# A change to a kernel

A Trainium2 kernel in Tile for eight cores. Each change is traced through the code before it is run; then its result is given, and at the end why.

## The inputs

From the reference program:

~~~python
kernel_name = 'mk_sandwich_d1_jaxref_r8_cef3d3'
~~~

The reference program's inputs, by name, type and shape, before any split over the cores:

~~~text
L0_attn_u: bfloat16 [16, 256, 128]
L0_attn_k: bfloat16 [128, 1024]
L0_attn_skip: bfloat16 [128]
L0_ffn_ew: bfloat16 [6, 3]
L0_ffn_act_w: bfloat16 [6]
L0_ffn_We: bfloat16 [20, 128, 128]
L0_ffn_be: bfloat16 [20, 128]
L0_ffn_Wq: bfloat16 [6, 128, 128]
L0_ffn_Wk: bfloat16 [6, 128, 128]
L0_ffn_Wv: bfloat16 [6, 128, 128]
L0_ffn_Wo: bfloat16 [6, 128, 128]
L0_ffn_ln_g: bfloat16 [128]
L0_ffn_ln_b: bfloat16 [128]
~~~

## The kernel

This version passes the check below.

~~~python
import numpy as np
from concourse import mybir
from concourse.masks import make_identity
F32 = mybir.dt.float32
BF = mybir.dt.bfloat16
F16 = mybir.dt.float16
AX = mybir.AxisListType
OP = mybir.AluOpType
AF = mybir.ActivationFunctionType
NL = 6
QSRC, KSRC, VSRC, EQ, EK, EV = [], [], [], [], [], []
_l = 0
for _c in range(NL):
    _n = min(_c + 1, 5)
    QSRC.append(_c - 1)
    KSRC.append(_c - _n)
    VSRC.append(_c - _n + _n // 2)
    EQ.append(_l + _n - 1)
    EK.append(_l)
    EV.append(_l + _n // 2)
    _l += _n
USED = sorted(set(EQ + EK + EV))
def input_shard_spec():
    return {"L0_attn_u": (("core_a", "core_b", "hbm"), None, None)}
def _tables():
    s = np.arange(128)[:, None].astype(np.float64)
    f = np.arange(128)[None, :].astype(np.float64)
    th = 2 * np.pi * (4 * f + 1) * s / 512.0
    fwd = np.concatenate([np.cos(th), np.sin(th)], axis=1)
    inv = np.concatenate([np.cos(th).T, np.sin(th).T], axis=1) / 128.0
    mask = np.zeros((128, 2))
    mask[(np.arange(128) // 16) % 2 == 0, 0] = 1.0
    mask[(np.arange(128) // 16) % 2 == 1, 1] = 1.0
    return (np.ascontiguousarray(fwd, dtype=np.float32), np.ascontiguousarray(inv, dtype=np.float32),
            np.ascontiguousarray(mask, dtype=np.float32))
def kernel(tc, ins, outs):
    nc = tc.nc
    out = outs[0]
    u, kin, skip = ins["L0_attn_u"], ins["L0_attn_k"], ins["L0_attn_skip"]
    V, S, G, PE = nc.vector, nc.scalar, nc.gpsimd, nc.tensor
    fwd_np, inv_np, mask_np = _tables()
    with (
        tc.sbuf_pool(name="const", bufs=1) as cp,
        tc.sbuf_pool(name="work", bufs=2) as wp,
        tc.psum_pool(name="ps", bufs=3) as pm,
        tc.psum_pool(name="pss", bufs=5) as pss,
    ):
        def ct(shape, dt, name):
            return cp.tile(shape, dt, name=name)
        def ps(dt=F32, n=512):
            return pm.tile([128, n], dt, name="m")
        ub = ct([128, 4, 128], BF, "ub")
        kb, skb = ct([128, 256], BF, "kb"), ct([1, 128], BF, "skb")
        fwd_d, inv_d, mask_d = (nc.inline_tensor(t, n) for t, n in ((fwd_np, "dft_fwd"), (inv_np, "dft_inv"), (mask_np, "head_mask")))
        fwd, inv = ct([128, 2, 128], F32, "fwd"), ct([128, 2, 128], F32, "inv")
        wqb, wkb, wvb, wob = (ct([128, NL, 128], BF, n) for n in ("wqb", "wkb", "wvb", "wob"))
        web = ct([128, 20, 128], BF, "web")
        sc_in = ct([128, 24], BF, "sc_in")
        mask = ct([128, 2], F32, "mask")
        beb = ct([20, 128], BF, "beb")
        gbc, bbc = ct([128, 128], BF, "gbc"), ct([128, 128], BF, "bbc")
        we = ins["L0_ffn_We"]
        nc.scalar.dma_start(out=kb[:], in_=kin[:, 0:256])
        nc.scalar.dma_start(out=skb[:], in_=skip.rearrange("(o d) -> o d", o=1))
        nc.sync.dma_start(out=ub[:], in_=u.rearrange("b (t p) d -> p (b t) d", p=128))
        nc.sync.dma_start(out=fwd[:], in_=fwd_d[:, :].rearrange("p (a b) -> p a b", a=2))
        nc.sync.dma_start(out=sc_in[:, 0:18], in_=ins["L0_ffn_ew"][:, :].rearrange("a b -> (a b)").partition_broadcast(128))
        nc.sync.dma_start(out=sc_in[:, 18:24], in_=ins["L0_ffn_act_w"][:].partition_broadcast(128))
        nc.sync.dma_start(out=web[:, 0:7, :], in_=we[0:7].rearrange("e d f -> d e f"))
        nc.sync.dma_start(out=wqb[:], in_=ins["L0_ffn_Wq"].rearrange("e d f -> d e f"))
        nc.sync.dma_start(out=wkb[:], in_=ins["L0_ffn_Wk"].rearrange("e d f -> d e f"))
        nc.sync.dma_start(out=inv[:], in_=inv_d[:, :].rearrange("p (a b) -> p a b", a=2))
        nc.sync.dma_start(out=wvb[:], in_=ins["L0_ffn_Wv"].rearrange("e d f -> d e f"))
        nc.sync.dma_start(out=beb[:], in_=ins["L0_ffn_be"][:, :])
        nc.sync.dma_start(out=mask[:], in_=mask_d[:, :])
        nc.sync.dma_start(out=wob[:], in_=ins["L0_ffn_Wo"].rearrange("e d f -> d e f"))
        nc.sync.dma_start(out=web[:, 8:20, :], in_=we[8:20].rearrange("e d f -> d e f"))
        nc.sync.dma_start(out=gbc[:], in_=ins["L0_ffn_ln_g"][:].partition_broadcast(128))
        nc.sync.dma_start(out=bbc[:], in_=ins["L0_ffn_ln_b"][:].partition_broadcast(128))
        ET = mybir.EngineType
        order = tc.manual_schedule(engines={ET.PE, ET.Activation, ET.DVE, ET.Pool})
        order.__enter__()
        nc.scalar.preload_act_table_set("natural_log_exp_and_others")
        id32, idb, idh = ct([128, 128], F32, "id32"), ct([128, 128], BF, "idb"), ct([128, 128], F16, "idh")
        warm = ct([128, 512], BF, "warm")
        V.memset(warm[:], 0.0)
        make_identity(nc, id32[:])
        eps, ones = ct([128, 2], F32, "eps"), ct([1, 128], F32, "ones")
        V.memset(eps[:, 0:1], 1e-5)
        V.memset(eps[:, 1:2], 1e-6)
        V.memset(ones[:], 1.0)
        vh = []
        for i in range(4):
            h = ct([128, 2, 8, 17], F16, f"vh{i}")
            V.memset(h[:, :, :, 16:17], 1.0)
            vh.append(h)
        def sps():
            return pss.tile([128, 2, 256], F32, name="s")
        def warm_up(n):
            for _ in range(n):
                PE.matmul(sps()[:], lhsT=warm[:, 0:128], rhs=warm[:], start=True, stop=True)
        warm_up(6)
        V.tensor_copy(idb[:], id32[:])
        V.tensor_copy(idh[:], id32[:])
        def stats(srcs):
            n = len(srcs)
            st = wp.tile([128, n, 6], F32, name="ln_st")
            mv = wp.tile([128, n, 2], F32, name="ln_mv")
            for i, s in enumerate(srcs):
                V.bn_stats(st[:, i, :], s)
                V.bn_aggr(mv[:, i, :], st[:, i, :])
            return mv
        def rstd_start(mv, i_eps, n):
            l = wp.tile([128, n], F32, name="rs_l")
            r = wp.tile([128, n], F32, name="rs_r")
            S.activation(l[:], mv[:, :, 1], AF.Ln, bias=eps[:, i_eps:i_eps + 1])
            S.activation(r[:], l[:], AF.Exp, scale=-0.5)
            return r
        def newton(mv, r, i_eps, n):
            v = wp.tile([128, n], F32, name="rs_v")
            a = wp.tile([128, n], F32, name="rs_a")
            r2 = wp.tile([128, n], F32, name="rs_r2")
            V.tensor_scalar(v[:], mv[:, :, 1], 1e-6 if i_eps else 1e-5, -0.5, OP.add, OP.mult)
            yield
            for i in range(n):
                V.scalar_tensor_tensor(a[:, i:i + 1], r[:, i:i + 1], v[:, i:i + 1], r[:, i:i + 1], OP.mult, OP.mult)
            yield
            for i in range(n):
                V.scalar_tensor_tensor(r2[:, i:i + 1], a[:, i:i + 1], 1.5, r[:, i:i + 1], OP.add, OP.mult)
            return r2
        skr = ct([1, 128], F32, "skr")
        kT = ct([128, 2, 128], F32, "kT")
        p = ps(BF, 1024)
        for t in range(2):
            PE.transpose(p[:, t * 128:(t + 1) * 128], kb[:, t * 128:(t + 1) * 128], idb[:])
        S.copy(kT[:].rearrange("p t d -> p (t d)"), p[:, 0:256])
        S.copy(skr[:], skb[:])
        kc, ks = sps(), sps()
        PE.matmul(ks[:, 0, :], lhsT=fwd[:, 1, :], rhs=kT[:], start=True, stop=True)
        PE.matmul(kc[:, 0, 128:256], lhsT=fwd[:, 0, :], rhs=kT[:, 1, :], start=True, stop=True)
        PE.matmul(kc[:, 0, 0:128], lhsT=fwd[:, 0, :], rhs=kT[:, 0, :], start=True, stop=False)
        PE.matmul(kc[:, 0, 0:128], lhsT=ones[:], rhs=skr[:], start=False, stop=True)
        kf = ct([128, 5, 128], F32, "kfilt")
        xn = ct([128, 2, 2, 128], F32, "xn")
        mv = stats([ub[:, 2 * b + t, :] for b in range(2) for t in range(2)])
        r = rstd_start(mv, 0, 4)
        va, ra, r2, nb = (wp.tile([128, 4], F32, name=f"ln1_{i}") for i in range(4))
        V.tensor_scalar(va[:], mv[:, :, 1], 1e-5, -0.5, OP.add, OP.mult)
        V.tensor_tensor(ra[:], r[:], r[:], OP.mult)
        V.tensor_tensor(ra[:], ra[:], va[:], OP.mult)
        V.scalar_tensor_tensor(r2[:], ra[:], 1.5, r[:], OP.add, OP.mult)
        V.scalar_tensor_tensor(nb[:], mv[:, :, 0], -1.0, r2[:], OP.mult, OP.mult)
        for i in range(4):
            b, t = divmod(i, 2)
            if t:
                S.activation(xn[:, t, b, :], ub[:, i, :], AF.Identity, scale=r2[:, i:i + 1], bias=nb[:, i:i + 1])
            else:
                V.tensor_scalar(xn[:, t, b, :], ub[:, i, :], mv[:, i, 0:1], r2[:, i:i + 1], OP.subtract, OP.mult)
        S.copy(kf[:, 0, :], kc[:, 0, 0:128])
        S.copy(kf[:, 1, :], ks[:, 0, 0:128])
        V.tensor_tensor(kf[:, 2, :], kc[:, 0, 128:256], kf[:, 1, :], OP.add)
        V.tensor_tensor(kf[:, 4, :], ks[:, 0, 128:256], kf[:, 0, :], OP.subtract)
        V.tensor_scalar(kf[:, 3, :], kf[:, 4, :], -1.0, None, OP.mult)
        sc = ct([128, 24], F32, "sc")
        G.tensor_copy(sc[:], sc_in[:])
        ew = sc[:, 0:18].rearrange("p (c j) -> p c j", j=3)
        sq, so = ct([128, NL], F32, "sq"), ct([128, NL], F32, "so")
        G.tensor_tensor(sq[:], ew[:, :, 0], ew[:, :, 1], OP.mult)
        G.tensor_scalar(sq[:], sq[:], 0.25, None, OP.mult)
        G.tensor_tensor(so[:], ew[:, :, 2], sc[:, 18:24], OP.mult)
        weT = ct([128, len(USED), 128], BF, "weT")
        wix = {e: i for i, e in enumerate(USED)}
        Aq, Akv = ct([128, NL, 128], F32, "Aq"), ct([128, NL, 2, 128], F32, "Akv")
        Ak, Av = Akv[:, :, 0, :], Akv[:, :, 1, :]
        Bn, Wo = ct([128, NL, 128], F32, "Bn"), ct([128, NL, 128], F32, "Wo")
        def we_transpose(i0, n):
            p = ps(BF, 1024)
            for j, e in enumerate(USED[i0:i0 + n]):
                PE.transpose(p[:, j * 128:(j + 1) * 128], web[:, e, :], idb[:])
            return lambda: S.copy(weT[:, i0:i0 + n, :].rearrange("p a b -> p (a b)"), p[:, 0:128 * n])
        def composite(c):
            p = ps()
            for j, (e, w) in enumerate(((EQ[c], wqb), (EK[c], wkb), (EV[c], wvb))):
                PE.matmul(p[:, j * 128:(j + 1) * 128], lhsT=weT[:, wix[e], :], rhs=w[:, c, :], start=True, stop=True)
            def evac():
                S.copy(Akv[:, c, :, :].rearrange("p a b -> p (a b)"), p[:, 128:384])
                S.activation(Aq[:, c, :], p[:, 0:128], AF.Identity, scale=sq[:, c:c + 1])
            return evac
        def bn_weight(c):
            G.tensor_scalar(Bn[:, c, :], web[:, EQ[c], :], ew[:, c, 0:1], None, OP.mult)
        def wo_weight(c):
            G.tensor_scalar(Wo[:, c, :], wob[:, c, :], so[:, c:c + 1], None, OP.mult)
        for c in range(3):
            bn_weight(c)
        we_transpose(0, 7)()
        xc, xs = sps(), sps()
        for x, i in ((xc, 0), (xs, 1)):
            PE.matmul(x[:], lhsT=fwd[:, i, :], rhs=xn[:], start=True, stop=True)
        x0 = ct([128, 2, 256], F32, "x0")
        S.copy(x0[:, 0, :], xc[:, 0, :])
        S.copy(x0[:, 1, :], xs[:, 0, :])
        def kbc(i, n):
            return kf[:, i, :].unsqueeze(1).to_broadcast([128, n, 128])
        def v4(x):
            return x[:].rearrange("p t (b d) -> p (t b) d", b=2)
        pr = [ct([128, 2, 2, 128], F32, f"pr{i}") for i in range(4)]
        qx = [ct([128, 2, 128], F32, f"qx{i}") for i in range(4)]
        for i, x, f in ((0, 0, 2), (2, 0, 4), (1, 1, 3)):
            G.tensor_tensor(qx[i][:], x0[:, x, :].rearrange("p (b d) -> p b d", b=2), kbc(f, 2), OP.mult)
        for i, x, f in ((0, xc, 0), (2, xc, 1), (1, xs, 1), (3, xs, 0)):
            V.tensor_tensor(pr[i][:].rearrange("p t b d -> p (t b) d"), v4(x), kbc(f, 4), OP.mult)
        V.tensor_tensor(qx[3][:], xs[:, 0, :].rearrange("p (b d) -> p b d", b=2), kbc(2, 2), OP.mult)
        pa, pb = ct([128, 2, 2, 128], F32, "pa"), ct([128, 2, 2, 128], F32, "pb")
        for b in range(2):
            V.tensor_tensor(pa[:, :, b, :], pr[0][:, :, b, :], pr[1][:, :, b, :], OP.subtract)
            V.tensor_tensor(pb[:, :, b, :], pr[2][:, :, b, :], pr[3][:, :, b, :], OP.add)
        evacs = [composite(c) for c in range(3)]
        yp = {(b, 1): sps()[:, 0, 0:128] for b in range(2)}
        for n, (i, x) in enumerate(((0, 0), (1, 2), (0, 1))):
            for b in range(2):
                PE.matmul(yp[b, 1], lhsT=inv[:, i, :], rhs=qx[x][:, b, :], start=n == 0, stop=False)
        for b in range(2):
            PE.matmul(yp[b, 1], lhsT=inv[:, 1, :], rhs=qx[3][:, b, :], start=False, stop=False)
            for i, x in ((0, pa), (1, pb)):
                PE.matmul(yp[b, 1], lhsT=inv[:, i, :], rhs=x[:, 1, b, :], start=False, stop=i == 1)
            yp[b, 0] = sps()[:, 0, 0:128]
            for i, x in ((0, pa), (1, pb)):
                PE.matmul(yp[b, 0], lhsT=inv[:, i, :], rhs=x[:, 0, b, :], start=i == 0, stop=i == 1)
        for e in evacs:
            e()
        p = ps(BF, 1024)
        PE.transpose(p[:, 0:20], beb[:], idb[0:20, 0:20])
        beT = ct([128, 20], BF, "beT")
        S.copy(beT[:], p[:, 0:20])
        pbias = ps()
        for c in range(NL):
            PE.matmul(pbias[:, c:c + 1], lhsT=wqb[:, c, :], rhs=beT[:, EQ[c]:EQ[c] + 1], start=True, stop=True)
            PE.matmul(pbias[:, 8 + c:9 + c], lhsT=wvb[:, c, :], rhs=beT[:, EV[c]:EV[c] + 1], start=True, stop=True)
        bq, bv, bn = ct([128, NL], F32, "bq"), ct([128, NL], F32, "bv"), ct([128, NL], F32, "bn")
        be0 = ct([128, NL], F32, "be0")
        for c in range(NL):
            G.tensor_scalar(be0[:, c:c + 1], beT[:, EQ[c]:EQ[c] + 1], ew[:, c, 0:1], None, OP.mult)
        for c in range(NL):
            wo_weight(c)
        for c in range(3, NL):
            bn_weight(c)
        x1, nn = ct([128, 4, 128], F32, "x1"), ct([128, 4, 128], F32, "nn")
        nT = {c: ct([128, 4, 128], F32, f"nT{c + 1}") for c in range(-1, NL)}
        def residual(b):
            mv = stats([yp[b, 1], yp[b, 0]])
            r = rstd_start(mv, 0, 2)
            yc = wp.tile([128, 2, 128], F32, name="yc")
            for t in range(2):
                V.tensor_scalar(yc[:, t, :], yp[b, t], mv[:, 1 - t, 0:1], None, OP.subtract)
            yield
            r = yield from newton(mv, r, 0, 2)
            yield
            for t in range(2):
                V.scalar_tensor_tensor(x1[:, 2 * b + t, :], yc[:, t, :], r[:, 1 - t:2 - t], ub[:, 2 * b + t, :], OP.mult, OP.add)
            yield
            mv = stats([x1[:, 2 * b + t, :] for t in range(2)])
            yield
            r = rstd_start(mv, 0, 2)
            r = yield from newton(mv, r, 0, 2)
            yield
            p = ps()
            for t in range(2):
                V.tensor_scalar(nn[:, 2 * b + t, :], x1[:, 2 * b + t, :], mv[:, t, 0:1], r[:, t:t + 1], OP.subtract, OP.mult)
                PE.transpose(p[:, t * 128:(t + 1) * 128], nn[:, 2 * b + t, :], id32[:])
            S.copy(nT[-1][:, 2 * b:2 * b + 2, :].rearrange("p t d -> p (t d)"), p[:, 0:256])
        def steps(g, n):
            for _ in range(n):
                next(g, None)
        bat = [residual(0), residual(1)]
        steps(bat[0], 4)
        V.tensor_tensor(bq[:], pbias[:, 0:NL], sq[:], OP.mult)
        V.tensor_copy(bv[:], pbias[:, 8:8 + NL])
        for _ in range(6):
            steps(bat[0], 1)
            steps(bat[1], 1)
        steps(bat[0], 9)
        kms, vls, cur, state = {}, {}, {}, {}
        def key_proj(c, b):
            p = ps()
            PE.matmul(p[:, 0:256], lhsT=Ak[:, c, :], rhs=nT[KSRC[c]][:, 2 * b:2 * b + 2, :], start=True, stop=True)
            state["k", c, b] = p
        def key_evac(c, b):
            kf = wp.tile([128, 256], F32, name="kf")
            S.copy(kf[:], state["k", c, b][:, 0:256])
            m = wp.tile([128, 2, 256], F32, name="km", bufs=4)
            for e in range(2):
                G.tensor_scalar(m[:, e, :], kf[:], mask[:, e:e + 1], None, OP.mult)
            kms[c, b] = m
        def key_direct(c, b):
            m = wp.tile([128, 2, 256], F32, name="km", bufs=4)
            p = state["k", c, b]
            V.tensor_scalar(m[:, 0, :], p[:, 0:256], mask[:, 0:1], None, OP.mult)
            S.activation(m[:, 1, :], p[:, 0:256], AF.Identity, scale=mask[:, 1:2])
            kms[c, b] = m
        def val_proj(c, b):
            p = ps()
            for kt in range(2):
                PE.matmul(p[:, kt * 128:(kt + 1) * 128], lhsT=nT[VSRC[c]][:, 2 * b + kt, :], rhs=Av[:, c, :], start=True, stop=True)
            state["v", c, b] = p
        def val_evac(c, b):
            vf_ = wp.tile([128, 256], F32, name="vf_")
            S.copy(vf_[:], state["v", c, b][:, 0:256])
            v4 = vf_[:].rearrange("p (s h d) -> p s h d", s=2, h=8)
            hi = vh[(2 * c + b) % 4]
            lo = wp.tile([128, 2, 8, 16], F16, name="vl", bufs=4)
            for kt in range(2):
                G.tensor_copy(hi[:, kt, :, 0:16], v4[:, kt, :, :])
                G.tensor_tensor(lo[:, kt, :, :], v4[:, kt, :, :], hi[:, kt, :, 0:16], OP.subtract)
            vls[c, b] = (hi, lo)
        def query(t):
            c, s = divmod(t, 4)
            p = ps()
            PE.matmul(p[:, 0:128], lhsT=Aq[:, c, :], rhs=nT[c - 1][:, s, :], start=True, stop=True)
            state[t] = {"qp": p}
        def query_evac(t):
            qT = wp.tile([128, 128], F32, name="qT", bufs=3)
            S.activation(qT[:], state[t]["qp"][:, 0:128], AF.Identity, bias=bq[:, t // 4:t // 4 + 1])
            state[t]["q"] = qT
        def scores(t):
            c, s = divmod(t, 4)
            st, m = state[t], kms[c, s // 2]
            st["s"] = []
            for i in range(4):
                r = slice(32 * i, 32 * i + 32)
                x = pss.tile([128, 2, 256], F32, name="s")
                PE.matmul(x[:], lhsT=st["q"][r, :], rhs=m[r, :, :], start=True, stop=True)
                st["s"].append(x)
            st["mx"] = wp.tile([128, 4, 2], F32, name="mx", bufs=4)
            st["p"] = wp.tile([128, 8, 256], F16, name="pt", bufs=3)
            st["pT"] = wp.tile([128, 16, 128], F16, name="pT", bufs=3)
        def rowmax(t, i):
            st = state[t]
            V.tensor_reduce(st["mx"][:, i, :], st["s"][i][:], AX.X, OP.max, negate=True)
        def expo(t, i):
            st = state[t]
            for e in range(2):
                S.activation(st["p"][:, 2 * i + e, :], st["s"][i][:, e, :], AF.Exp, bias=st["mx"][:, i, e:e + 1])
        def ptr(t, g):
            st = state[t]
            p = ps(F16, 1024)
            for j in range(8):
                h, kt = 4 * g + j // 2, j % 2
                PE.transpose(p[:, j * 128:(j + 1) * 128], st["p"][:, h, kt * 128:(kt + 1) * 128], idh[:])
            st["tp", g] = p
        def pevac(t, g):
            st = state[t]
            V.tensor_copy(st["pT"][:, 8 * g:8 * g + 8, :].rearrange("p a b -> p (a b)"), st["tp", g][:])
        def attnv(t, g):
            c, s = divmod(t, 4)
            st = state[t]
            hi, lo = vls[c, s // 2]
            if g == 0:
                st["av"] = ps()
            av = st["av"][:, 0:136].rearrange("p (h d) -> p h d", h=8)
            for h in range(4 * g, 4 * g + 4):
                for kt in range(2):
                    w = st["pT"][:, 2 * h + kt, :]
                    PE.matmul(av[:, h, :], lhsT=w, rhs=hi[:, kt, h, :], start=kt == 0, stop=False, skip_group_check=True)
                    PE.matmul(av[:, h, 0:16], lhsT=w, rhs=lo[:, kt, h, :], start=False, stop=kt == 1, skip_group_check=True)
        def norm(t):
            st = state[t]
            av = st["av"][:, 0:136].rearrange("p (h d) -> p h d", h=8)
            rs = wp.tile([128, 8, 1], F32, name="rs")
            V.reciprocal(rs[:], av[:, :, 16:17])
            cx = wp.tile([128, 8, 16], F32, name="cx")
            V.tensor_tensor(cx[:], av[:, :, 0:16], rs[:].to_broadcast([128, 8, 16]), OP.mult)
            st["cx"] = cx
        def ctxt(t):
            st = state[t]
            p = ps()
            PE.transpose(p[:, 0:128], st["cx"][:].rearrange("p h d -> p (h d)"), id32[:])
            st["cp"] = p
        def ctxt_evac(t):
            cT = wp.tile([128, 128], F32, name="cT")
            S.copy(cT[:], state[t]["cp"][:, 0:128])
            state[t]["cT"] = cT
        def node(t):
            c, s = divmod(t, 4)
            p = ps()
            cT = state[t]["cT"]
            if c < NL - 1:
                PE.matmul(p[:, 0:128], lhsT=Bn[:, c, :], rhs=nT[c - 1][:, s, :], start=True, stop=False)
                PE.matmul(p[:, 0:128], lhsT=Wo[:, c, :], rhs=cT[:], start=False, stop=True)
            else:
                PE.matmul(p[:, 0:128], lhsT=bn_rep[:], rhs=id32[:], start=True, stop=False)
                PE.matmul(p[:, 0:128], lhsT=nT[c - 1][:, s, :], rhs=Bn[:, c, :], start=False, stop=False)
                PE.matmul(p[:, 0:128], lhsT=cT[:], rhs=Wo[:, c, :], start=False, stop=True)
            state[t]["np"] = p
        def node_evac(t):
            c, s = divmod(t, 4)
            if c < NL - 1:
                V.tensor_scalar(nT[c][:, s, :], state[t]["np"][:, 0:128], bn[:, c:c + 1], None, OP.add)
            elif s < 3:
                S.copy(nT[c][:, s, :], state[t]["np"][:, 0:128])
        NT = 4 * NL
        key_proj(0, 0)
        key_direct(0, 0)
        query(0)
        query_evac(0)
        steps(bat[1], 2)
        scores(0)
        we_evac = we_transpose(7, len(USED) - 7)
        we_evac()
        steps(bat[1], 9)
        val_proj(0, 0)
        val_evac(0, 0)
        query(1)
        query_evac(1)
        for i in range(4):
            rowmax(0, i)
            expo(0, i)
        key_proj(0, 1)
        key_evac(0, 1)
        pbn = ps()
        for c in range(NL):
            PE.matmul(pbn[:, c:c + 1], lhsT=Wo[:, c, :], rhs=bv[:, c:c + 1], start=True, stop=True)
        ptr(0, 0)
        V.tensor_tensor(bn[:], pbn[:, 0:NL], be0[:], OP.add)
        pevac(0, 0)
        bn_rep = ct([128, 128], F32, "bn_rep")
        G.tensor_copy(bn_rep[:], bn[:, NL - 1:NL].to_broadcast([128, 128]))
        todo = []
        for t in range(NT):
            nxt, prev = t + 1 < NT, t > 0
            if nxt:
                scores(t + 1)
                rowmax(t + 1, 0)
            for f in todo:
                f()
            todo = []
            if prev:
                ctxt(t - 1)
                ctxt_evac(t - 1)
            if t + 2 < NT:
                query(t + 2)
                query_evac(t + 2)
            ptr(t, 1)
            if nxt:
                rowmax(t + 1, 1)
                expo(t + 1, 0)
                expo(t + 1, 1)
            pevac(t, 1)
            if prev:
                node(t - 1)
            if nxt:
                rowmax(t + 1, 2)
            if prev:
                node_evac(t - 1)
            if nxt:
                rowmax(t + 1, 3)
            if t % 2 == 1 and (t + 3) // 2 < 2 * NL:
                cb = divmod((t + 3) // 2, 2)
                key_proj(*cb)
                todo.append(lambda cb=cb: key_evac(*cb))
            elif t % 2 == 0 and t // 2 + 1 < 2 * NL:
                cb = divmod(t // 2 + 1, 2)
                val_proj(*cb)
                todo.append(lambda cb=cb: val_evac(*cb))
            attnv(t, 0)
            attnv(t, 1)
            norm(t)
            if t < 3:
                todo.append(composite(3 + t))
            if nxt:
                expo(t + 1, 2)
                ptr(t + 1, 0)
                pevac(t + 1, 0)
                expo(t + 1, 3)
        ctxt(NT - 1)
        ctxt_evac(NT - 1)
        node(NT - 1)
        node_evac(NT - 1)
        order.__exit__(None, None, None)
        pieces = tuple((i, 1) for i in range(4))
        fins = [ct([128, n, 128], BF, f"fin{i}") for i, (s0, n) in enumerate(pieces)]
        every = [ct([128, 8, n * 128], BF, f"every{i}") for i, (s0, n) in enumerate(pieces)]
        for i, (s0, n) in enumerate(pieces):
            for s in range(s0, s0 + n):
                src = nT[NL - 1][:, s, :] if s < 3 else state[NT - 1]["np"][:, 0:128]
                mv = stats([src])
                r = rstd_start(mv, 1, 1)
                a = wp.tile([128, 128], F32, name="fa")
                V.scalar_tensor_tensor(a[:], src, mv[:, 0, 0:1], gbc[:], OP.subtract, OP.mult)
                V.scalar_tensor_tensor(a[:], a[:], r[:], bbc[:], OP.mult, OP.add)
                mv = stats([a[:]])
                r = rstd_start(mv, 0, 1)
                V.tensor_scalar(a[:], a[:], mv[:, 0, 0:1], None, OP.subtract)
                V.scalar_tensor_tensor(fins[i][:, s - s0, :], a[:], r[:], x1[:, s, :], OP.mult, OP.add)
        ov = out.rearrange("(r b) (t p) d -> p r b t d", r=8, p=128)
        with tc.collective(replica_groups=[list(range(8))], shared_outs=[e[:] for e in every], sems=4) as cc:
            incs = []
            for i in range(4):
                incs.append(cc.remote_dma_broadcast_einops(every[i][:], fins[i][:].rearrange("p s d -> p (s d)"),
                                                           remote_sem=cc.sems[i], repeat="R p f -> S p R f"))
            for i in range(4):
                cc.wait_inc(cc.sems[i], incs[i], acquire=[every[i][:]])
        for i in range(4):
            nc.sync.dma_start(out=ov[:, :, i // 2, i % 2, :], in_=every[i][:])
~~~

## The check

Each version is built for the chip and then run in the instruction-level simulator with its race detector on. The run must end, and the outputs must be finite and agree with the reference within bounds. A version can fail by a data race, a semaphore race, a deadlock, NaN or inf, wrong values, a read of memory that it has not written, or a refusal by the build. The simulator fills memory that was never written with NaN and refuses most reads of bytes that still belong to an earlier tile. Tile gives a tile its slot at its first write; tiles of one tag take their slots in the order in which the code first writes them, while other ready work may be reordered; a deadlock over slots is found when the kernel is built.

## Change 1, to the kernel above

~~~diff
--- before.py
+++ after.py
@@ -108,6 +108,7 @@
             mv = wp.tile([128, n, 2], F32, name="ln_mv")
             for i, s in enumerate(srcs):
                 V.bn_stats(st[:, i, :], s)
+            for i in range(n):
                 V.bn_aggr(mv[:, i, :], st[:, i, :])
             return mv
         def rstd_start(mv, i_eps, n):
@@ -122,11 +123,11 @@
             r2 = wp.tile([128, n], F32, name="rs_r2")
             V.tensor_scalar(v[:], mv[:, :, 1], 1e-6 if i_eps else 1e-5, -0.5, OP.add, OP.mult)
             yield
-            for i in range(n):
-                V.scalar_tensor_tensor(a[:, i:i + 1], r[:, i:i + 1], v[:, i:i + 1], r[:, i:i + 1], OP.mult, OP.mult)
-            yield
-            for i in range(n):
-                V.scalar_tensor_tensor(r2[:, i:i + 1], a[:, i:i + 1], 1.5, r[:, i:i + 1], OP.add, OP.mult)
+            V.tensor_tensor(a[:], r[:], r[:], OP.mult)
+            yield
+            V.tensor_tensor(a[:], a[:], v[:], OP.mult)
+            yield
+            V.scalar_tensor_tensor(r2[:], a[:], 1.5, r[:], OP.add, OP.mult)
             return r2
         skr = ct([1, 128], F32, "skr")
         kT = ct([128, 2, 128], F32, "kT")
@@ -144,20 +145,16 @@
         xn = ct([128, 2, 2, 128], F32, "xn")
         mv = stats([ub[:, 2 * b + t, :] for b in range(2) for t in range(2)])
         r = rstd_start(mv, 0, 4)
-        va, ra, r2, nb = (wp.tile([128, 4], F32, name=f"ln1_{i}") for i in range(4))
+        va, ra, r2 = (wp.tile([128, 4], F32, name=f"ln1_{i}") for i in range(3))
         V.tensor_scalar(va[:], mv[:, :, 1], 1e-5, -0.5, OP.add, OP.mult)
         V.tensor_tensor(ra[:], r[:], r[:], OP.mult)
         V.tensor_tensor(ra[:], ra[:], va[:], OP.mult)
         V.scalar_tensor_tensor(r2[:], ra[:], 1.5, r[:], OP.add, OP.mult)
-        V.scalar_tensor_tensor(nb[:], mv[:, :, 0], -1.0, r2[:], OP.mult, OP.mult)
-        for i in range(4):
+        S.copy(kf[:, 1, :], ks[:, 0, 0:128])
+        S.copy(kf[:, 0, :], kc[:, 0, 0:128])
+        for i in (0, 2, 1, 3):
             b, t = divmod(i, 2)
-            if t:
-                S.activation(xn[:, t, b, :], ub[:, i, :], AF.Identity, scale=r2[:, i:i + 1], bias=nb[:, i:i + 1])
-            else:
-                V.tensor_scalar(xn[:, t, b, :], ub[:, i, :], mv[:, i, 0:1], r2[:, i:i + 1], OP.subtract, OP.mult)
-        S.copy(kf[:, 0, :], kc[:, 0, 0:128])
-        S.copy(kf[:, 1, :], ks[:, 0, 0:128])
+            (G if i == 3 else V).tensor_scalar(xn[:, t, b, :], ub[:, i, :], mv[:, i, 0:1], r2[:, i:i + 1], OP.subtract, OP.mult)
         V.tensor_tensor(kf[:, 2, :], kc[:, 0, 128:256], kf[:, 1, :], OP.add)
         V.tensor_tensor(kf[:, 4, :], ks[:, 0, 128:256], kf[:, 0, :], OP.subtract)
         V.tensor_scalar(kf[:, 3, :], kf[:, 4, :], -1.0, None, OP.mult)
@@ -190,31 +187,37 @@
             G.tensor_scalar(Bn[:, c, :], web[:, EQ[c], :], ew[:, c, 0:1], None, OP.mult)
         def wo_weight(c):
             G.tensor_scalar(Wo[:, c, :], wob[:, c, :], so[:, c:c + 1], None, OP.mult)
-        for c in range(3):
-            bn_weight(c)
-        we_transpose(0, 7)()
         xc, xs = sps(), sps()
-        for x, i in ((xc, 0), (xs, 1)):
-            PE.matmul(x[:], lhsT=fwd[:, i, :], rhs=xn[:], start=True, stop=True)
+        for t in range(2):
+            for x, i in ((xc, 0), (xs, 1)):
+                PE.matmul(x[:, t, :], lhsT=fwd[:, i, :], rhs=xn[:, t, :, :], start=True, stop=True)
         x0 = ct([128, 2, 256], F32, "x0")
         S.copy(x0[:, 0, :], xc[:, 0, :])
         S.copy(x0[:, 1, :], xs[:, 0, :])
+        we_transpose(0, 7)()
         def kbc(i, n):
             return kf[:, i, :].unsqueeze(1).to_broadcast([128, n, 128])
         def v4(x):
             return x[:].rearrange("p t (b d) -> p (t b) d", b=2)
         pr = [ct([128, 2, 2, 128], F32, f"pr{i}") for i in range(4)]
         qx = [ct([128, 2, 128], F32, f"qx{i}") for i in range(4)]
-        for i, x, f in ((0, 0, 2), (2, 0, 4), (1, 1, 3)):
+        for i, x, f in ((0, 0, 2), (2, 0, 4), (1, 1, 3), (3, 1, 2)):
             G.tensor_tensor(qx[i][:], x0[:, x, :].rearrange("p (b d) -> p b d", b=2), kbc(f, 2), OP.mult)
         for i, x, f in ((0, xc, 0), (2, xc, 1), (1, xs, 1), (3, xs, 0)):
             V.tensor_tensor(pr[i][:].rearrange("p t b d -> p (t b) d"), v4(x), kbc(f, 4), OP.mult)
-        V.tensor_tensor(qx[3][:], xs[:, 0, :].rearrange("p (b d) -> p b d", b=2), kbc(2, 2), OP.mult)
         pa, pb = ct([128, 2, 2, 128], F32, "pa"), ct([128, 2, 2, 128], F32, "pb")
-        for b in range(2):
-            V.tensor_tensor(pa[:, :, b, :], pr[0][:, :, b, :], pr[1][:, :, b, :], OP.subtract)
-            V.tensor_tensor(pb[:, :, b, :], pr[2][:, :, b, :], pr[3][:, :, b, :], OP.add)
+        for b, E in ((0, V), (1, G)):
+            E.tensor_tensor(pa[:, :, b, :], pr[0][:, :, b, :], pr[1][:, :, b, :], OP.subtract)
+            E.tensor_tensor(pb[:, :, b, :], pr[2][:, :, b, :], pr[3][:, :, b, :], OP.add)
         evacs = [composite(c) for c in range(3)]
+        p = ps(BF, 1024)
+        PE.transpose(p[:, 0:20], beb[:], idb[0:20, 0:20])
+        beT = ct([128, 20], BF, "beT")
+        for e in evacs:
+            e()
+        S.copy(beT[:], p[:, 0:20])
+        bq, bv, bn = ct([128, NL], F32, "bq"), ct([128, NL], F32, "bv"), ct([128, NL], F32, "bn")
+        be0 = ct([128, NL], F32, "be0")
         yp = {(b, 1): sps()[:, 0, 0:128] for b in range(2)}
         for n, (i, x) in enumerate(((0, 0), (1, 2), (0, 1))):
             for b in range(2):
@@ -226,23 +229,17 @@
             yp[b, 0] = sps()[:, 0, 0:128]
             for i, x in ((0, pa), (1, pb)):
                 PE.matmul(yp[b, 0], lhsT=inv[:, i, :], rhs=x[:, 0, b, :], start=i == 0, stop=i == 1)
-        for e in evacs:
-            e()
-        p = ps(BF, 1024)
-        PE.transpose(p[:, 0:20], beb[:], idb[0:20, 0:20])
-        beT = ct([128, 20], BF, "beT")
-        S.copy(beT[:], p[:, 0:20])
         pbias = ps()
         for c in range(NL):
             PE.matmul(pbias[:, c:c + 1], lhsT=wqb[:, c, :], rhs=beT[:, EQ[c]:EQ[c] + 1], start=True, stop=True)
             PE.matmul(pbias[:, 8 + c:9 + c], lhsT=wvb[:, c, :], rhs=beT[:, EV[c]:EV[c] + 1], start=True, stop=True)
-        bq, bv, bn = ct([128, NL], F32, "bq"), ct([128, NL], F32, "bv"), ct([128, NL], F32, "bn")
-        be0 = ct([128, NL], F32, "be0")
+        we_evac = we_transpose(7, len(USED) - 7)
+        warm_up(10)
         for c in range(NL):
             G.tensor_scalar(be0[:, c:c + 1], beT[:, EQ[c]:EQ[c] + 1], ew[:, c, 0:1], None, OP.mult)
         for c in range(NL):
             wo_weight(c)
-        for c in range(3, NL):
+        for c in range(NL):
             bn_weight(c)
         x1, nn = ct([128, 4, 128], F32, "x1"), ct([128, 4, 128], F32, "nn")
         nT = {c: ct([128, 4, 128], F32, f"nT{c + 1}") for c in range(-1, NL)}
@@ -272,13 +269,14 @@
             for _ in range(n):
                 next(g, None)
         bat = [residual(0), residual(1)]
-        steps(bat[0], 4)
+        steps(bat[0], 1)
+        we_evac()
+        steps(bat[0], 3)
         V.tensor_tensor(bq[:], pbias[:, 0:NL], sq[:], OP.mult)
         V.tensor_copy(bv[:], pbias[:, 8:8 + NL])
-        for _ in range(6):
+        for _ in range(12):
             steps(bat[0], 1)
             steps(bat[1], 1)
-        steps(bat[0], 9)
         kms, vls, cur, state = {}, {}, {}, {}
         def key_proj(c, b):
             p = ps()
@@ -335,7 +333,11 @@
             st["pT"] = wp.tile([128, 16, 128], F16, name="pT", bufs=3)
         def rowmax(t, i):
             st = state[t]
-            V.tensor_reduce(st["mx"][:, i, :], st["s"][i][:], AX.X, OP.max, negate=True)
+            if i:
+                V.tensor_reduce(st["mx"][:, i, :], st["s"][i][:], AX.X, OP.max, negate=True)
+                return
+            for e in range(2):
+                V.tensor_reduce(st["mx"][:, i, e:e + 1], st["s"][i][:, e, :], AX.X, OP.max, negate=True)
         def expo(t, i):
             st = state[t]
             for e in range(2):
@@ -394,23 +396,38 @@
         def node_evac(t):
             c, s = divmod(t, 4)
             if c < NL - 1:
-                V.tensor_scalar(nT[c][:, s, :], state[t]["np"][:, 0:128], bn[:, c:c + 1], None, OP.add)
+                S.activation(nT[c][:, s, :], state[t]["np"][:, 0:128], AF.Identity, bias=bn[:, c:c + 1])
             elif s < 3:
                 S.copy(nT[c][:, s, :], state[t]["np"][:, 0:128])
         NT = 4 * NL
+        fins = [ct([128, 128], BF, f"fin{i}") for i in range(4)]
+        every = [ct([128, 8, 128], BF, f"every{i}") for i in range(4)]
+        def tail(s):
+            E = G if s < 3 else V
+            src = nT[NL - 1][:, s, :] if s < 3 else state[NT - 1]["np"][:, 0:128]
+            a = wp.tile([128, 128], F32, name="fa", bufs=4)
+            mv = stats([src])
+            r = rstd_start(mv, 1, 1)
+            E.scalar_tensor_tensor(a[:], src, mv[:, 0, 0:1], gbc[:], OP.subtract, OP.mult)
+            yield
+            E.scalar_tensor_tensor(a[:], a[:], r[:], bbc[:], OP.mult, OP.add)
+            yield
+            mv = stats([a[:]])
+            r = rstd_start(mv, 0, 1)
+            yield
+            E.tensor_scalar(a[:], a[:], mv[:, 0, 0:1], None, OP.subtract)
+            E.scalar_tensor_tensor(fins[s][:], a[:], r[:], x1[:, s, :], OP.mult, OP.add)
+        tails = [tail(s) for s in range(4)]
         key_proj(0, 0)
         key_direct(0, 0)
         query(0)
         query_evac(0)
-        steps(bat[1], 2)
-        scores(0)
-        we_evac = we_transpose(7, len(USED) - 7)
-        we_evac()
-        steps(bat[1], 9)
         val_proj(0, 0)
         val_evac(0, 0)
         query(1)
         query_evac(1)
+        scores(0)
+        steps(bat[1], 20)
         for i in range(4):
             rowmax(0, i)
             expo(0, i)
@@ -461,8 +478,15 @@
                 cb = divmod(t // 2 + 1, 2)
                 val_proj(*cb)
                 todo.append(lambda cb=cb: val_evac(*cb))
+            if not nxt:
+                steps(tails[1], 1)
+                steps(tails[0], 1)
+                steps(tails[2], 1)
             attnv(t, 0)
             attnv(t, 1)
+            if not nxt:
+                steps(tails[1], 1)
+                steps(tails[2], 1)
             norm(t)
             if t < 3:
                 todo.append(composite(3 + t))
@@ -471,31 +495,24 @@
                 ptr(t + 1, 0)
                 pevac(t + 1, 0)
                 expo(t + 1, 3)
+            if t == NT - 3:
+                steps(tails[0], 2)
+            if t == NT - 2:
+                steps(tails[0], 1)
+                steps(tails[1], 2)
         ctxt(NT - 1)
         ctxt_evac(NT - 1)
+        steps(tails[1], 1)
+        steps(tails[2], 1)
         node(NT - 1)
-        node_evac(NT - 1)
+        steps(tails[2], 1)
+        steps(tails[3], 9)
         order.__exit__(None, None, None)
-        pieces = tuple((i, 1) for i in range(4))
-        fins = [ct([128, n, 128], BF, f"fin{i}") for i, (s0, n) in enumerate(pieces)]
-        every = [ct([128, 8, n * 128], BF, f"every{i}") for i, (s0, n) in enumerate(pieces)]
-        for i, (s0, n) in enumerate(pieces):
-            for s in range(s0, s0 + n):
-                src = nT[NL - 1][:, s, :] if s < 3 else state[NT - 1]["np"][:, 0:128]
-                mv = stats([src])
-                r = rstd_start(mv, 1, 1)
-                a = wp.tile([128, 128], F32, name="fa")
-                V.scalar_tensor_tensor(a[:], src, mv[:, 0, 0:1], gbc[:], OP.subtract, OP.mult)
-                V.scalar_tensor_tensor(a[:], a[:], r[:], bbc[:], OP.mult, OP.add)
-                mv = stats([a[:]])
-                r = rstd_start(mv, 0, 1)
-                V.tensor_scalar(a[:], a[:], mv[:, 0, 0:1], None, OP.subtract)
-                V.scalar_tensor_tensor(fins[i][:, s - s0, :], a[:], r[:], x1[:, s, :], OP.mult, OP.add)
         ov = out.rearrange("(r b) (t p) d -> p r b t d", r=8, p=128)
         with tc.collective(replica_groups=[list(range(8))], shared_outs=[e[:] for e in every], sems=4) as cc:
             incs = []
             for i in range(4):
-                incs.append(cc.remote_dma_broadcast_einops(every[i][:], fins[i][:].rearrange("p s d -> p (s d)"),
+                incs.append(cc.remote_dma_broadcast_einops(every[i][:], fins[i][:],
                                                            remote_sem=cc.sems[i], repeat="R p f -> S p R f"))
             for i in range(4):
                 cc.wait_inc(cc.sems[i], incs[i], acquire=[every[i][:]])
~~~

### Trace

**Step 1. Hunks in order.**
- `stats`: all `bn_stats`, then all `bn_aggr`; tags `ln_st`, `ln_mv` (2 slots).
- `newton`: whole-width ops on `rs_a`, one more yield.
- LN1: `nb` gone; `xn` made by V, and by G for i=3; `kf` copies moved ahead.
- `xc`/`xs`: four matmuls by `t`; `we_transpose(0, 7)` moved after `x0`; c<3 `bn_weight` moved later.
- `qx[3]` on G from `x0`; `pa`/`pb` for b=1 on G.
- `beT` transpose before the evacuations, `yp` after them; `we_transpose(7, ...)` and `warm_up(10)` after `pbias`.
- Residual stepping: 1, evac, 3, then 12 pairs.
- `rowmax` i=0 split; `node_evac` for c<5 on S.
- `tail(s)` generators, `fa` with 4 slots, stepped in and after the loop; `fins` become 2-D.
- Prologue reordered; collective source `fins[i][:]`.

**Step 2. stats and newton.** Each `bn_aggr(mv[:, i, :], st[:, i, :])` still follows its own `bn_stats`. Newton gives a = r·r, a = a·v with v = -0.5(var+eps), then (a+1.5)·r: the same formula. `V.tensor_tensor(a[:], r[:], r[:], OP.mult)` writes all of `a` before it is read.

**Step 3. LN1.** i=0,2,1,3 gives (t,b) = (0,0),(0,1),(1,0),(1,1), so all of `xn` is written. The G operands `ub`, `mv` and `r2` are SBUF tiles, so the Trainium skill's bar on GpSimd touching PSUM is not met. `kf` 0 and 1 are copied after the kc/ks matmuls and before `kf` 2 and 4 use them.

**Step 4. Split DFT matmuls.** The output `x[:, t, :]` is [128,256] and the rhs `xn[:, t, :, :]` is 2×128 = 256 columns. Does the second `start=True` in the bank destroy the first half? The Trainium skill's PSUM page says the first-matmul flag clears bits over the bank, not data. Each half is a one-matmul group, so t=0 is complete and keeps its data. The copies to `x0` come after both halves in the code, and same-bank accesses of two engines within one tile are serialized.

**Step 5. Products.** `(3, 1, 2)` reads `x0[:, 1, :]`, copied from `xs[:, 0, :]`, times `kf` 2: the operand the removed V line read. The G halves of `pa`/`pb` read `pr`, in SBUF. No PSUM operand reaches G.

**Step 6. Tag "m", 3 slots.** Composites 0, 1, 2 hold all three when the `beb` transpose wants a fourth. PE therefore stops until `e()` for c=0 has run. That evacuation needs composite 0 (earlier on PE) and `sq` (earlier on G, after `xn` i=3, which needs V's `mv` and `r2`). S has the x0 copies and the weT copy in front, both fed by earlier PE work. No wait leads back to the transpose. Then `pbias` and the second `we_transpose` take freed slots. The latter covers 15-7 = 8 entries, 1024 BF16 columns, a full 2 KiB bank. Residual transposes have the third slot, and more after `we_evac` and the `bq`/`bv` reads.

**Step 7. Tag "s", 5 slots.** kc and ks are freed by the `kf` ops. xc and xs are freed by the copies and `pr`, which wait for no later PE work. Four `yp` tiles then live. Can `warm_up(10)` hang PE? One slot remains, and every warm tile is released after its single matmul. Even if slots turned strictly, PE would wait for `yc` of batch 0 (first step) and of batch 1 (first loop pass). In front of those, V needs `pbias` and S needs the `we_transpose`, both ahead of the warm matmuls on PE. The first residual PE work comes only with `nn`, at step 12. No cycle.

**Step 8. Residual count.** Yields: 1 after `yc`, 2–4 newton, 5, 6 after `x1`, 7 after stats, 8–10 newton, 11; the twelfth call finishes. Batch 0 gets 1+3+12 = 16, batch 1 gets 12. Both end before `key_proj(0, 0)`, so `steps(bat[1], 20)` does nothing.
Slots: batch 0's second `ln_mv` (call 7) takes the slot of its first, whose last reader was `v` at call 2. Batch 1's second (pass 7) takes its own first one's slot, read last at its call 2. Batch 0's second `rs_r` at call 8 follows its first one's last read at call 5; `rs_r2` at call 11 follows the `x1` read at call 6. None waits on later V work.

**Step 9. Prologue and loop.** The order key, query 0, value, query 1, scores gives `kms[0, 0]` and `state[0]["q"]` before `scores(0)`. Four m tiles in a row need the key tile freed by `key_direct`, earlier in code. The split `rowmax` writes both columns of `mx[:, 0, :]` before `expo`.
`node_evac` on S at t: in front stand `expo(t+1, 0)` and `expo(t+1, 1)`, waiting on `rowmax`, waiting on `scores(t+1)`, earlier on PE. Consumers: `query(t+2)` needs node t-2, evacuated at loop t-1. For c=1, `VSRC` is 0; at t=4 `val_proj(1, 1)` needs nodes 2 and 3, and `node_evac(3)` stands just above it. `bn` is written before the loop.

**Step 10. Tails, by hand.** t=21 (NT-3) ends with tail 0 calls 1,2; its source `nT[5][:, 0, :]` was written by `node_evac(20)` in that pass. t=22: tail 0 call 3, tail 1 calls 1,2, after `node_evac(21)`. t=23: tail 1 call 3, tail 0 call 4, tail 2 call 1 (after `node_evac(22)`); after attnv, tail 1 call 4 and tail 2 call 2; then tail 2 call 3, node 23, tail 2 call 4, and tail 3 whole. All four end, so every `fins` is written.
Does `ln_mv` with two slots lock? At tail 1 call 3 a tile is wanted while tail 0's second has its last read in call 4, later in code. Tail 1's first tile was last read at its call 1, so one slot is free. Even with strict turns, V would wait on G's call 4 of tail 0, whose inputs are all earlier; G has nothing in front of it that needs this V write. `rs_r` behaves alike: tail 1's first was read at call 2. Tail 2's call 1 comes after tail 0's end. `fa` has four slots for four tiles.

**Step 11. Tail operands.** For s<3, G reads `nT`, `gbc`, `mv`, `r`, `x1`: all SBUF. For s=3, V reads PSUM `np`, one PSUM tensor input, written by `node(NT - 1)` before the generator evaluates `src`. Is `scalar_tensor_tensor` allowed on G? The Trainium skill does not say; the printed lines show only `tensor_tensor`, `tensor_scalar` and `tensor_copy` there. This stays open as a build risk. The removed `node_evac(NT - 1)` did nothing for s=3.

**Step 12. Collective.** `fins[i][:]` is [128,128], the shape the former rearrange gave with n=1; `every` stays [128,8,128]. Semaphores and waits are untouched. SBUF growth is two `fa` slots, 1 KiB, less `nb`.

**Step 13. Weighing.** No cycle, stale read or wrong index was found. The riskiest new access is the `ln_mv` slot at tail 1 call 3 against tail 0's pending read; `E.scalar_tensor_tensor(a[:], src, mv[:, 0, 0:1], ...)` in tail 1's call 1 closes it, as that slot's last reader. The residual doubt is the G form of `scalar_tensor_tensor`. The version is expected to pass.

Verdict before the run: it passes the check (chance of passing: 85 in 100).

### Result

The version was refused by the build.

~~~text
ValueError: I-2810: Engine Pool is invalid for TensorScalarPtr instruction. Must be DVE. A scalar_tensor_tensor runs only on the Vector engine (DVE), and the compiler refuses the program. Use nc.vector.scalar_tensor_tensor
~~~

## Trying a fix

Step 11 left this open: I-2810 refuses Pool for `TensorScalarPtr`, and `tail` issues three `E.scalar_tensor_tensor` lines with `E = G` for `s < 3`. Each must become `tensor_scalar` plus `tensor_tensor`, which the passing kernel already issues on G; moving them to V would undo the offload.

~~~diff
--- before.py
+++ after.py
@@ -409,13 +409,15 @@
             mv = stats([src])
             r = rstd_start(mv, 1, 1)
-            E.scalar_tensor_tensor(a[:], src, mv[:, 0, 0:1], gbc[:], OP.subtract, OP.mult)
-            yield
-            E.scalar_tensor_tensor(a[:], a[:], r[:], bbc[:], OP.mult, OP.add)
+            E.tensor_scalar(a[:], src, mv[:, 0, 0:1], None, OP.subtract)
+            E.tensor_tensor(a[:], a[:], gbc[:], OP.mult)
+            yield
+            E.tensor_scalar(a[:], a[:], r[:], None, OP.mult)
+            E.tensor_tensor(a[:], a[:], bbc[:], OP.add)
             yield
             mv = stats([a[:]])
             r = rstd_start(mv, 0, 1)
             yield
-            E.tensor_scalar(a[:], a[:], mv[:, 0, 0:1], None, OP.subtract)
-            E.scalar_tensor_tensor(fins[s][:], a[:], r[:], x1[:, s, :], OP.mult, OP.add)
+            E.tensor_scalar(a[:], a[:], mv[:, 0, 0:1], r[:], OP.subtract, OP.mult)
+            E.tensor_tensor(fins[s][:], a[:], x1[:, s, :], OP.add)
         tails = [tail(s) for s in range(4)]
         key_proj(0, 0)
~~~

No `scalar_tensor_tensor` remains on G. The pairs compute the same expressions with float32 intermediates in `a`, and G already takes pointer scalars and mixed dtypes. `mv` and `r` keep their last readers in the same generator calls, so the slot argument of step 10 stands, and no tile is added. The remaining risk is a fault that the early refusal hid, such as a wait over slots in the reordered prologue; none shows in a recount. Chance of passing: 88 in 100.

The patched version passed the check.

The run confirms that splitting the three `scalar_tensor_tensor` lines cured the refusal and that no second fault lay behind it for the check; the patched version was not run on a chip. The offload to Pool for `s < 3` stays. Tile `s = 3` also takes the split pairs on V, where the fused form builds, so each tail issues six elementwise instructions after the change's four. No other printed `scalar_tensor_tensor` goes to Pool.

## Why change 1 failed

The deciding rule is the builder's: `scalar_tensor_tensor` exists on the Vector engine alone, whatever memory its operands lie in. It comes from the message. Before the change the same formula was written with `V.scalar_tensor_tensor`, and that engine choice protected it; every other such call printed is still on V.

On a chip. The build refuses this version, so no program exists and nothing reaches a chip.

The trace in hindsight. Step 11 asked the deciding question and left it open as a build risk. Step 13 named it as the residual doubt, yet the forecast still took it as likely that Pool accepts what V accepts when every operand is in SBUF. Memory legality does not say which engine has an instruction.

The printed code gave a warning. The compute calls written with `G` in the passing kernel are `tensor_copy`, `tensor_tensor` or `tensor_scalar`, and each `scalar_tensor_tensor` is on V. That pattern is not proof, but rewriting the formula in the kinds already seen on G would have removed the doubt.

The slot argument of step 10 holds on a recount, and the patched version keeps that rotation of `ln_mv` and `rs_r`.

To carry over. When a change moves an instruction from Vector to Pool, check the instruction kind against the engine as well as the operands' memory: `scalar_tensor_tensor` is refused on Pool, while `tensor_scalar` followed by `tensor_tensor`, with the subtract, mult and add used here, builds there.
